# A change to a kernel

A Trainium2 kernel in raw Bass. Each change is traced through the code before it is run; then its result is given, and at the end why.

## The inputs

The reference program's inputs, by name, type and shape:

~~~text
L0_attn_x: float32 [8, 1024, 128]
L0_attn_wq: float32 [128, 128]
L0_attn_wk: float32 [128, 128]
L0_attn_wv: float32 [128, 128]
L0_attn_wgq: float32 [128, 64]
L0_attn_wgk: float32 [128, 64]
L0_attn_wgv: float32 [128, 64]
L0_attn_r_out_w: float32 [64, 128]
L0_attn_gate_local_w: float32 [16, 8]
L0_attn_gate_remote_w: float32 [16, 8]
L0_attn_w_out: float32 [128, 128]
L0_ffn_kernel: bfloat16 [128, 128]
L0_ffn_input_scale: float32 [1]
L0_ffn_kernel_scale: float32 [1]
L0_ffn_bias: bfloat16 [128]
L1_attn_A: float32 [128, 128]
L1_attn_B: float32 [128, 128]
L1_attn_W_in: float32 [128, 128]
L1_attn_b_in: float32 [128]
L1_attn_W_gate: float32 [128, 128]
L1_attn_b_gate: float32 [128]
L1_attn_W_out: float32 [128, 128]
L1_attn_b_out: float32 [128]
L1_ffn_Wr: float32 [128, 8]
L1_ffn_br: float32 [8]
L1_ffn_W1: float32 [8, 128, 512]
L1_ffn_b1: float32 [8, 512]
L1_ffn_W2: float32 [8, 128, 512]
L1_ffn_b2: float32 [8, 512]
L1_ffn_W3: float32 [8, 512, 128]
L1_ffn_b3: float32 [8, 128]
~~~

## The kernel

This version passes the check below. Parts that the changes do not touch are left out, as marked.

~~~python
from contextlib import ExitStack
import concourse.bass as bass
from concourse import mybir
F32 = mybir.dt.float32
BF16 = mybir.dt.bfloat16
F16 = mybir.dt.float16
U32 = mybir.dt.uint32
ALU = mybir.AluOpType
ACT = mybir.ActivationFunctionType
AX = mybir.AxisListType
P = 128
B, S, D = 8, 1024, 128
NJ = S // P
# ... lines 14 to 31 stand in the diff
class Cut:
    def __init__(self, area):
        self.area, self.at = area, 0
    def take(self, n, dt=F32):
        words = n if dt == F32 else (n + 1) // 2
        words += words % 2
        v = self.area[:, self.at:self.at + words]
        self.at += words
        assert self.at <= WORK, self.at
        return v if dt == F32 else v.bitcast(dt)
class Memory:
    pass
class Arrays:
    def __init__(self, aps):
        (self.x, self.wq, self.wk, self.wv, self.wgq, self.wgk, self.wgv, self.r_out_w, self.gate_local_w,
         self.gate_remote_w, self.w_out, self.f_kernel, self.f_sin, self.f_sk, self.f_bias, self.A, self.B,
         self.W_in, self.b_in, self.W_gate, self.b_gate, self.W_out, self.b_out, self.Wr, self.br, self.W1, self.b1,
         self.W2, self.b2, self.W3, self.b3) = aps
def lay_out(nc, ctx):
    def sb(name, shape, dt=F32):
        return ctx.enter_context(nc.sbuf_tensor(name, shape, dt))
    m = Memory()
    m.X = sb("X", [P, NU, D])
# ... lines 55 to 61 left out
    m.Wst = mflat[:, 0:ef]
    m.W3s = mflat[:, ef:2 * ef].rearrange("p (e n) -> p e n", e=E)
    m.stats = sb("stats", [P, NU, 6])
    m.mv = sb("mv", [P, NU, 2])
    m.rstd = sb("rstd", [P, NU])
    m.nhalf = sb("nhalf", [P, NU])
    m.ident = sb("ident", [P, P])
# ... lines 69 to 81 left out
    m.wr = sb("wr", [P, E])
# ... lines 83 to 85 left out
    m.bcol = sb("bcol", [P, 3])
    m.bout = sb("bout", [P, D])
    m.fsc = sb("fsc", [P, 5])
    m.br = sb("br", [P, E])
    m.iota8 = sb("iota8", [P, E])
    m.routp = sb("routp", [LD, D])
    m.w5T = sb("w5T", [P, 6, D])
    m.fk = sb("fk", [P, D], BF16)
    m.fkq = sb("fkq", [P, D], BF16)
    m.fbias = sb("fbias", [P, D], BF16)
# ... lines 96 to 102 stand in the diff
    m.gvx = sb("gvx", [P, B * NC4, 2, 9])
    m.glr = sb("glr", [P, NU, 2 * H])
    m.psum = ctx.enter_context(nc.psum_tensor("psum", [P, 8 * 512], F32))
    m.ps = [m.psum[:, 512 * n:512 * (n + 1)] for n in range(8)]
    return m
def setup(nc, ctx, m, a):
    s_w = ctx.enter_context(nc.semaphore("s_w"))
# ... lines 110 to 112 left out
    m.s_x = [ctx.enter_context(nc.semaphore(f"s_x{j}")) for j in range(NJ)]
# ... lines 114 to 116 left out
    m.b12r = c.take(2 * DFF)[0:E].rearrange("p (n d) -> p n d", n=2)
# ... lines 118 to 120 left out
    def rowb(v):
        return v.rearrange("(o n) -> o n", o=1).broadcast_to([P, v.shape[0]])
    for dst, src in ((m.wq, a.wq), (m.wk, a.wk), (m.wv, a.wv), (m.wgq, a.wgq), (m.wgk, a.wgk), (m.wgv, a.wgv),
                     (m.rout, a.r_out_w), (m.fk, a.f_kernel), (m.wr, a.Wr)):
# ... lines 125 to 144 left out
    with nc.Block() as block:
# ... lines 146 to 151 left out
        def _(act):
            for dst, src in loads:
                act.dma_start(dst, src).then_inc(s_w, 16)
        @block.gpsimd
        def _(e):
            done = [0]
            def step(ins):
                ins.then_inc(s_const, 1)
                done[0] += 1
                e.wait_ge(s_const, done[0])
# ... lines 162 to 180 left out
        def _(e):
            done = [0]
            def step(ins):
                ins.then_inc(s_dve, 1)
                done[0] += 1
                e.wait_ge(s_dve, done[0])
# ... lines 187 to 200 left out
            e.wait_ge(s_w, 16 * len(loads))
# ... lines 202 to 223 left out
        def _(e):
            e.wait_ge(s_const, m.const_ident)
            e.wait_ge(s_w, 16 * len(loads))
# ... lines 227 to 245 left out
MOMENTS = 6
def moments(e, s_step, before, st, mean, ve):
    n = [0]
    def step(ins):
        ins.then_inc(s_step, 1)
        n[0] += 1
        e.wait_ge(s_step, before + n[0])
    m1, q1, m2, q2 = (st[:, :, k] for k in (1, 2, 4, 5))
    step(e.tensor_tensor(mean, m1, m2, ALU.subtract))
    step(e.scalar_tensor_tensor(ve, mean, 0.25, mean, ALU.mult, ALU.mult))
    step(e.tensor_tensor(q1, q1, q2, ALU.add))
    step(e.scalar_tensor_tensor(ve, q1, 1.0 / D, ve, ALU.mult, ALU.add))
    step(e.tensor_tensor(mean, m1, m2, ALU.add))
    e.tensor_scalar(mean, mean, 0.5, None, ALU.mult)
    step(e.tensor_scalar(ve, ve, EPS, None, ALU.add))
    assert n[0] == MOMENTS
def norm_all(nc, ctx, m, a):
    def sem(name):
        return ctx.enter_context(nc.semaphore(name))
    s_st, s_var, s_rs = sem("ln1_stats"), sem("ln1_var"), sem("ln1_rstd")
# ... lines 266 to 271 left out
    with nc.Block() as block:
# ... lines 273 to 319 left out
        def _(e):
            def turn(j, k):
                e.wait_ge(s_xn, j + 1)
                for h in range(2):
                    if not isinstance(j, int) or j >= 2:
                        e.wait_ge(s_cp, 2 * (j - 2) + h + 1)
                    for b in range(HALF):
                        last = e.transpose(m.ps[2 * k + h][:, D * b:D * (b + 1)], xn[k][:, HALF * h + b, :], m.ident[:, :])
                    last.then_inc(s_tr, 1)
# ... lines 329 to 349 left out
def wait(e, semaphore, value):
    if not isinstance(value, int) or value > 0:
        e.wait_ge(semaphore, value)
def skewed(e, front, back, n, peeled=1):
    def body(t):
        front(2 * t + 1, 1)
        back(2 * t, 0)
        front(2 * t + 2, 0)
        back(2 * t + 1, 1)
# ... lines 359 to 366 left out
def local_attention(nc, ctx, m, a):
    def sem(name):
        return ctx.enter_context(nc.semaphore("local_" + name))
    s_xd, s_qkg, s_kt, s_gt, s_qx, s_v, s_vx, s_ones = (sem(n) for n in ("windows", "qkg", "k", "gates", "q", "v", "v_kept", "ones"))
    s_sc, s_sm, s_mx, s_sub, s_exp = (sem(n) for n in ("scores", "masked", "max", "shifted", "exp"))
    s_t, s_ptd, s_pta, s_pv, s_rec, s_o = (sem(n) for n in ("turned", "turned_dve", "turned_act", "pv", "norm", "out"))
# ... lines 373 to 387 left out
    with nc.Block() as block:
# ... lines 389 to 408 left out
        def _(e):
            def turn(i, k):
                e.wait_ge(s_exp, 2 * i + k + 1)
                for r in range(2):
                    if k == 0:
                        wait(e, s_pta if r else s_ptd, 2 * i)
                    else:
                        e.wait_ge(s_pta if r else s_ptd, 2 * i + 1)
                    for b in range(NB):
                        last = e.transpose(bank_t[r][:, P * b:P * b + P],
                                           Pr[:, NB * k + b, 2 * r:2 * r + 2, :].rearrange("p g k -> p (g k)"), m.ident[:, :])
                    last.then_inc(s_t, 1)
# ... lines 421 to 471 left out
        def _(e):
# ... lines 473 to 483 left out
            def front(i, v, var):
# ... lines 485 to 494 left out
                for n in range(4):
                    e.wait_ge(s_sc, 4 * i + n + 1)
                    wait(e, s_exp, 2 * (i - 1))
                    half = slice(2 * (n % 2), 2 * (n % 2) + 2)
# ... lines 499 to 574 left out
def latent_attention(nc, ctx, m, a):
    def sem(name):
        return ctx.enter_context(nc.semaphore("latent_" + name))
    s_gq, s_gqk, s_sc, s_sm, s_mx, s_sub, s_exp = (sem(n) for n in ("q", "q_kept", "scores", "masked", "max", "shifted", "exp"))
    s_t, s_pt, s_pv, s_rec, s_lat, s_t2, s_lt, s_rm, s_gr = (sem(n) for n in ("turned", "turned_kept", "pv", "recip", "normed", "out_turned", "out_kept", "remote", "gated"))
    s_mix, s_t3, s_mt, s_wo, s_x, s_st = (sem(n) for n in ("mixed", "mix_turned", "mix_kept", "projected", "added", "stats"))
# ... lines 581 to 599 left out
    bq, bs, bw, bt, bo, b2, br, b3 = m.ps
    with nc.Block() as block:
        @block.tensor
        def _(e):
# ... lines 604 to 610 left out
            def turn(u, k, j):
                e.wait_ge(s_exp, u + 1)
                wait(e, s_pt, u)
                for n in range(4):
                    last = e.transpose(bt[:, P * n:P * n + P], Pl[k % 2][:, P * n:P * n + P], m.ident[:, :])
                last.then_inc(s_t, 1)
# ... lines 617 to 642 left out
        def _(e):
# ... lines 644 to 659 left out
            def gate(u, k, j):
# ... lines 661 to 665 left out
            def add(u, k, j):
                e.wait_ge(s_wo, u + 1)
                e.tensor_tensor(m.X[:, u, :], m.X[:, u, :], bw[:, 0:D], ALU.add).then_inc(s_x, 1)
            def stat(u, k, j):
                e.wait_ge(s_x, u + 1)
                e.bn_stats(m.stats[:, u, :], m.X[:, u, :]).then_inc(s_st, 1)
# ... lines 672 to 693 left out
        def _(e):
# ... lines 695 to 706 left out
            def keep_out(u, k, j):
                e.wait_ge(s_t2, u + 1)
                wait(e, s_rm, u - 1)
                e.copy(latT[k % 2], b2[0:LD, 0:P]).then_inc(s_lt, 1)
            def keep_mix(u, k, j):
                e.wait_ge(s_t3, u + 1)
                wait(e, s_wo, u - 1)
                e.copy(finT[k % 2], b3[:, 0:P]).then_inc(s_mt, 1)
            pipeline(e, [(0, keep_q), (1, exps), (3, keep_pt), (5, keep_out), (7, keep_mix)], NU, W, 2 * W)
def ffn(nc, ctx, m, a):
    def sem(name):
        return ctx.enter_context(nc.semaphore("ffn_" + name))
    s_mo, s_rs, s_n, s_q, s_t, s_qt, s_y, s_y1, s_y2, s_x, s_st = (
        sem(n) for n in ("moments", "rstd", "normed", "rounded", "turned", "turned_kept", "product", "scaled", "biased", "added", "stats"))
# ... lines 721 to 730 left out
    with nc.Block() as block:
        @block.vector
        def _(e):
            moments(e, s_mo, 0, m.stats[:, :, :], m.mv[:, :, 0], m.mv[:, :, 1])
            e.wait_ge(s_rs, 1)
            per = [0]
            def rounded(i, k, j):
# ... lines 738 to 742 left out
                def step(ins):
                    ins.then_inc(s_n, 1)
                    n[0] += 1
                    e.wait_ge(s_n, FFN_STEPS * i + n[0])
# ... lines 747 to 752 left out
            def stat(i, k, j):
                e.wait_ge(s_x, i + 1)
                for b in range(B):
                    last = e.bn_stats(m.stats[:, B * i + b, :], m.X[:, B * i + b, :])
                last.then_inc(s_st, 1)
            pipeline(e, [(0, rounded), (2, stat)], NJ, 2, 2)
            e.wait_ge(s_st, NJ)
            moments(e, s_mo, MOMENTS, m.stats[:, :, :], m.mv[:, :, 0], m.mv[:, :, 1])
        @block.gpsimd
        def _(e):
            e.wait_ge(s_mo, MOMENTS)
            e.tensor_tensor(m.rstd[:, :], m.mv[:, :, 1], m.nhalf[:, :], ALU.pow).then_inc(s_rs, 1)
            def bias(i, k, j):
                e.wait_ge(s_y1, 2 * i + 2)
                wait(e, s_x, i - 1)
                e.tensor_tensor(y2[k].rearrange("p (b n) -> p b n", b=B), y1[k].rearrange("p (b n) -> p b n", b=B),
                                m.fbias[:, :].rearrange("p (o n) -> p o n", o=1).broadcast_to([P, B, D]), ALU.add).then_inc(s_y2, 1)
                e.wait_ge(s_y2, i + 1)
                x = m.X[:, bass.ds(B * i, B), :]
                e.tensor_tensor(x, x, y2[k].rearrange("p (b n) -> p b n", b=B), ALU.add).then_inc(s_x, 1)
            pipeline(e, [(1, bias)], NJ, 2, 2)
            e.wait_ge(s_mo, 2 * MOMENTS)
            e.tensor_tensor(m.rstd[:, :], m.mv[:, :, 1], m.nhalf[:, :], ALU.pow).then_inc(s_rs, 1)
            e.wait_ge(s_rs, 2)
        @block.tensor
        def _(e):
            def turn(i, k, j):
                e.wait_ge(s_q, i + 1)
                wait(e, s_qt, i - 1)
                for b in range(B):
                    last = e.transpose(m.ps[k][:, :].bitcast(BF16)[:, P * b:P * b + P], qb[k][:, D * b:D * b + D], m.identb[:, :])
                last.then_inc(s_t, 1)
# ... lines 785 to 794 left out
        def _(e):
            def keep(i, k, j):
                e.wait_ge(s_t, i + 1)
                wait(e, s_y, 2 * (i - 1))
                e.copy(qT[k], m.ps[k][:, :].bitcast(BF16)).then_inc(s_qt, 1)
            def scale(i, k, j):
                wait(e, s_y2, i - 1)
                for h in range(2):
                    e.wait_ge(s_y, 2 * i + h + 1)
                    e.activation(y1[k][:, 512 * h:512 * h + 512], m.ps[2 + 2 * k + h][:, :], ACT.Copy, scale=m.fsc[:, 4:5]).then_inc(s_y1, 1)
            pipeline(e, [(0, keep), (1, scale)], NJ, 2, 2)
FFN_STEPS = 10
def split_weights(nc, ctx, m, a):
    s_in = ctx.enter_context(nc.semaphore("experts_loaded"))
    s_w3 = ctx.enter_context(nc.semaphore("experts_down_loaded"))
    s_z = ctx.enter_context(nc.semaphore("b3_zeros"))
    s_hi, s_lo = (ctx.enter_context(nc.semaphore(n)) for n in ("experts_high", "experts_low"))
    st = m.Wst.rearrange("p (e f) -> p e f", e=E)
    with nc.Block() as block:
        @block.sync
        def _(sp):
            sp.dma_start(st, a.W1.rearrange("e d f -> d e f")).then_inc(s_in, 16)
            for c in range(NC4):
                sp.dma_start(m.W3s[:, :, D * c:D * c + D], a.W3[:, P * c:P * c + P, :].rearrange("e p n -> p e n")).then_inc(s_w3, 16)
            sp.wait_ge(s_z, 1)
            for b in range(B):
                sp.dma_start(m.b3bd[E * b:E * (b + 1), D * b:D * (b + 1)], a.b3).then_inc(s_w3, 16)
            sp.wait_ge(s_lo, 1)
            sp.dma_start(st, a.W2.rearrange("e d f -> d e f")).then_inc(s_in, 16)
            sp.wait_ge(s_w3, 16 * (NC4 + B))
        @block.gpsimd
        def _(e):
            e.memset(m.b3bd, 0.0).then_inc(s_z, 1)
        @block.scalar
        def _(e):
            for n, hi in enumerate((m.W1h, m.W2h)):
                e.wait_ge(s_in, 16 * n + 16)
                e.copy(hi, st).then_inc(s_hi, 1)
        @block.vector
        def _(e):
            for n, (hi, lo) in enumerate(((m.W1h, m.W1l), (m.W2h, m.W2l))):
                e.wait_ge(s_hi, n + 1)
                e.tensor_tensor(lo, st, hi, ALU.subtract).then_inc(s_lo, 1)
# ... lines 838 to 866 stand in the diff
    ix = c.take(B * E).bitcast(U32).rearrange("p (b e) -> p b e", b=B)
    ixf = c.take(B * 2).rearrange("p (b e) -> p b e", b=B)
    ws = c.take(B * 2).rearrange("p (b e) -> p b e", b=B)
    eq = [c.take(B * E).rearrange("p (b e) -> p b e", b=B) for _ in range(2)]
    cwp = c.take(P)
    cw = cwp[:, 0:B * E].rearrange("p (b e) -> p b e", b=B)
    cwT = c.take(P)[0:B * E]
# ... lines 874 to 944 stand in the diff
                            e.matmul(bA[ch % 2], m.W1l[:, x, f], xh, start=False, stop=True).then_inc(s_a, 1)
                            wait(e, s_h, two_back(g, ch, fresh))
                            e.matmul(bB[ch % 2], m.W2h[:, x, f], xh, start=True, stop=False)
                            e.matmul(bB[ch % 2], m.W2h[:, x, f], xl, start=False, stop=False)
# ... lines 949 to 1078 stand in the diff
                            e.wait_ge(s_sa, 4 * g_ + ch + 1)
                            wait(e, s_w3, two_back(g_, ch, fresh))
# ... lines 1081 to 1152 stand in the diff
            with e.Fori(0, NJ) as j:
# ... lines 1154 to 1160 stand in the diff
        m = lay_out(nc, ctx)
        m.out = out
        a = Arrays(arrays)
        for stage in stages:
            stage(nc, ctx, m, a)
        if dump:
            dump(nc, ctx, m)
_INS = {"x": "L0_attn_x", "wq": "L0_attn_wq", "wk": "L0_attn_wk", "wv": "L0_attn_wv", "wgq": "L0_attn_wgq",
# ... lines 1169 to 1173 left out
        "Wr": "L1_ffn_Wr", "br": "L1_ffn_br", "W1": "L1_ffn_W1", "b1": "L1_ffn_b1", "W2": "L1_ffn_W2",
# ... lines 1175 to 1190 left out
~~~

## The check

Each version is built for the chip and then run in the instruction-level simulator with its race detector on. The run must end, and the outputs must be finite and agree with the reference within bounds. A version can fail by a data race, a semaphore race, a deadlock, NaN or inf, wrong values, a read of memory that it has not written, or a refusal by the build. The simulator fills memory that was never written with NaN and refuses most reads of bytes that still belong to an earlier tile.

## Change 1, to the kernel above

~~~diff
--- before.py
+++ after.py
@@ -14,18 +14,22 @@
 NU = NJ * B
 H, HD = 16, 8
 HG, HH = 4, 4
+E, DFF = 8, 512
 WIN = 32
 NB = P // WIN
 KW = 2 * WIN
 XW = P + WIN
 LH, LD, NL = 8, 64, 64
 CHUNK = S // NL
-E, DFF = 8, 512
 NC4 = DFF // P
 EPS = 1e-5
 NEG = -1.0e30
 ISQ = float(1.0 / (8.0 ** 0.5))
-STEPS = 8
+STEPS = 7
+FIRST = P - STEPS * 2 * E
+PARTS = 5
+POST_TURN, POST_LOGITS, POST_GAP, POST_SHARES = 5, 9, 12, 14
+KP = 10
 HALF = 4
 N5 = HALF * P
 WORK = 14592
@@ -96,7 +100,7 @@
     m.b12 = sb("b12", [P, 2, NC4, E])
     m.st4 = sb("st4", [P, B, 6])
     m.mv4 = sb("mv4", [P, B, 2])
-    m.tick = sb("tick", [P, 2])
+    m.tick = sb("tick", [P, 8])
     m.rstd4 = sb("rstd4", [P, B])[:, :]
     m.gkbd = sb("gkbd", [LD, B, LH, NL])
     m.b3bd = m.gkbd[:, 0:2, :, :].rearrange("p b h n -> p (b h n)")
@@ -838,29 +842,34 @@
 def scan_and_experts(nc, ctx, m, a):
     def sem(name):
         return ctx.enter_context(nc.semaphore("x_" + name))
-    s_n3, s_t3, s_x3, s_pi, s_in, s_pg, s_g, s_c, s_u = (sem(n) for n in ("normed", "turned", "xT", "in_proj", "inp", "gate_proj", "gate", "carry", "drive"))
+    s_n3, s_t3, s_x3, s_pi, s_in, s_pg, s_g, s_gl, s_c = (
+        sem(n) for n in ("normed", "turned", "xT", "in_proj", "inp", "gate_proj", "gate_tanh", "gate_links", "carry"))
+    s_gc, s_k2, s_cb, s_u = (sem(n) for n in ("gate_moved", "carry_links", "carry_moved", "drive"))
     s_ch, s_th, s_r = (sem(n) for n in ("step_product", "step_tanh", "step_state"))
-    s_a, s_sa, s_b, s_h, s_w3, s_yd = (sem(n) for n in ("up_a", "silu", "up_b", "hidden", "down", "summed"))
-    s_S, s_po, s_xo, s_st, s_mo, s_rs, s_n4, s_t4, s_x4f, s_x4, s_pr, s_lg, s_d, s_w, s_k, s_cw, s_tc, s_ct, s_pb, s_xb = (
-        sem(n) for n in ("states", "out_proj", "residual", "stats4", "moments4", "rstd4", "normed4", "turned4", "xT4", "parts4", "logits_raw",
+    s_a, s_sa, s_b, s_h, s_w3, s_ys, s_yd = (
+        sem(n) for n in ("up_a", "silu", "up_b", "hidden", "down", "weighed", "summed"))
+    s_bo, s_S, s_po, s_xo, s_mo, s_rs, s_n4, s_t4, s_x4f, s_x4, s_pr, s_d, s_w, s_k, s_cw, s_tc, s_ct, s_pb, s_xb = (
+        sem(n) for n in ("out_biased", "states", "out_proj", "residual", "moments4", "rstd4", "normed4", "turned4", "xT4", "parts4",
                          "logits", "gap", "gap_tanh", "chain", "shares", "shares_turned", "shares_kept", "bias_sum", "biased"))
     s_out, s_z, s_tk = sem("written"), sem("zeroed"), sem("tick_zeroed")
     c = Cut(m.work)
     w = B * P
-    n3 = c.take(w).rearrange("p (b d) -> p b d", b=B)
-    x3T = c.take(w)
-    Sx = x3T.rearrange("p (b t) -> p b t", b=B)
-    inp = c.take(w)
-    inpv = inp.rearrange("p (b t) -> p b t", b=B)
+    n4 = c.take(w).rearrange("p (b d) -> p b d", b=B)
+    Sx = c.take(w).rearrange("p (b t) -> p b t", b=B)
     g = c.take(w)
     gv = g.rearrange("p (b t) -> p b t", b=B)
-    tmp = c.take(w)
+    inpN, gN, CN = [m.Wst[:, n * w:(n + 1) * w] for n in range(3)]
+    n3 = c.take(N5).rearrange("p (b d) -> p b d", b=HALF)
+    x3 = c.take(N5)
+    tmp = c.take(N5)
     Cb = c.take(B * (P + 1)).rearrange("p (b t) -> p b t", b=B)
     R = c.take(B * (P + 1)).rearrange("p (b t) -> p b t", b=B)
     x4f = c.take(w)
     x4h, x4l = c.take(w, F16), c.take(w, F16)
-    sa = [c.take(512) for _ in range(2)]
-    hb = [c.take(512) for _ in range(2)]
+    sa = [c.take(N5) for _ in range(2)]
+    hb = [c.take(N5) for _ in range(2)]
+    gT = c.take(N5)
+    yw = c.take(N5)
     th = [c.take(B) for _ in range(2)]
     lg = c.take(B * E).rearrange("p (b e) -> p b e", b=B)
     mx8 = c.take(B * E).rearrange("p (b e) -> p b e", b=B)
@@ -874,71 +883,119 @@
     U = m.psum[:, 0:1024]
     bU, bA, bB, bY, bZ = m.ps[0:2], m.ps[2:4], m.ps[4:6], m.ps[6], m.ps[7]
     AT, BT, WinT, WgT, WoT = (m.w5T[:, n, :] for n in range(5))
-    XR = 2 * MOMENTS
     def rounds(e, round_):
-        round_(0, True, False)
-        with e.Fori(1, NJ) as j:
-            round_(j, True, True)
-        round_(NJ, False, True)
-    def halves(e, j, body, flush):
+        round_(0, True, False, True)
+        with e.Fori(1, NJ - 1) as j:
+            round_(j, True, True, True)
+        round_(NJ - 1, True, True, False)
+        round_(NJ, False, True, False)
+    def halves(e, j, body, flush, ahead):
+        def turn(h, x, fresh, part):
+            body(16 * (j - 1) + 8 * h + x, FIRST + STEPS * (8 * h + x), h, x, fresh, part)
         with e.Fori(0, 2) as h:
-            body(16 * (j - 1) + 8 * h, 16 * j + 8 * h, h, 0, True)
-            with e.Fori(1, E) as x:
-                body(16 * (j - 1) + 8 * h + x, 16 * j + 8 * h + x, h, x, False)
+            written = PARTS if ahead else 1
+            for x in range(written):
+                turn(h, x, x == 0, x if ahead else None)
+            with e.Fori(written, E) as x:
+                turn(h, x, False, None)
             flush(16 * (j - 1) + 8 * h + 7, h)
     def two_back(g, ch, fresh):
         return 4 * g if fresh and ch == 0 else 4 * g + ch - 1
     with nc.Block() as block:
         @block.tensor
         def _(e):
-            def pre(j):
-                wait(e, s_h, 64 * (j - 1))
-                wait(e, s_yd, 16 * (j - 1))
-                e.wait_ge(s_n3, j + 1)
-                for h in range(2):
-                    for b in range(HALF):
-                        last = e.transpose(bA[h][:, P * b:P * b + P], n3[:, HALF * h + b, :], m.ident[:, :])
-                    last.then_inc(s_t3, 1)
-                for h in range(2):
-                    e.wait_ge(s_x3, 2 * j + h + 1)
-                    e.matmul(bB[h], WinT, x3T[:, 512 * h:512 * h + 512], start=True, stop=True).then_inc(s_pi, 1)
-                for h in range(2):
-                    e.wait_ge(s_in, 2 * j + h + 1)
-                    e.matmul(bA[h], WgT, inp[:, 512 * h:512 * h + 512], start=True, stop=True).then_inc(s_pg, 1)
-                for h in range(2):
-                    e.matmul(bU[h], BT, inpv.rearrange("p b t -> p t b")[:, 64 * h:64 * h + 64, :], start=True, stop=True)
-                e.wait_ge(s_c, j + 1)
-                for h in range(2):
-                    last = e.matmul(bU[h], AT, Cb[:, :, 0:P].rearrange("p b t -> p t b")[:, 64 * h:64 * h + 64, :], start=False, stop=True, skip_group_check=True)
-                last.then_inc(s_u, 1)
-            def step(T, t, s):
-                wait(e, s_r, T + s)
-                e.matmul(U[:, bass.ds(B * (t + s), B)], AT, R[:, :, bass.ds(t + s, 1)].rearrange("p b o -> p (b o)"),
+            def turned(q, h):
+                e.wait_ge(s_n3, q + 1)
+                wait(e, s_g, q)
+                for b in range(HALF):
+                    last = e.transpose(bZ[:, P * b:P * b + P], n3[:, b, :], m.ident[:, :])
+                last.then_inc(s_t3, 1)
+            def in_proj(q, h):
+                e.wait_ge(s_x3, q + 1)
+                e.matmul(bZ, WinT, x3, start=True, stop=True).then_inc(s_pi, 1)
+            def gate_proj(q, h):
+                e.wait_ge(s_in, q + 1)
+                e.matmul(bZ, WgT, inpN[:, bass.ds(N5 * h, N5)], start=True, stop=True).then_inc(s_pg, 1)
+            parts = {1: turned, 2: in_proj, 3: gate_proj}
+            def step(j, t):
+                wait(e, s_r, P * j + t)
+                if isinstance(t, int) and t == 0:
+                    e.wait_ge(s_u, j + 1)
+                e.matmul(U[:, bass.ds(B * t, B)], AT, R[:, :, bass.ds(t, 1)].rearrange("p b o -> p (b o)"),
                          start=False, stop=True, skip_group_check=True).then_inc(s_ch, 1)
-            def down(g, x, ch):
+            def start(j, scan, post):
+                if scan:
+                    wait(e, s_th, P * j)
+                    e.wait_ge(s_in, 2 * j + 2)
+                    for h in range(2):
+                        e.matmul(bU[h], BT, inpN.rearrange("p (b t) -> p t b", b=B)[:, 64 * h:64 * h + 64, :], start=True, stop=True)
+                if post:
+                    wait(e, s_h, 64 * (j - 1))
+                    wait(e, s_sa, 64 * (j - 1))
+                    e.wait_ge(s_S, j)
+                    for h in range(2):
+                        for b in range(HALF):
+                            last = e.matmul(bA[h][:, D * b:D * b + D], Sx[:, HALF * h + b, :], WoT, start=True, stop=True)
+                        last.then_inc(s_po, 1)
+                if scan:
+                    e.wait_ge(s_cb, j + 1)
+                    for h in range(2):
+                        last = e.matmul(bU[h], AT, Cb[:, :, 0:P].rearrange("p b t -> p t b")[:, 64 * h:64 * h + 64, :], start=False, stop=True, skip_group_check=True)
+                    last.then_inc(s_u, 1)
+            def turn4(j, h):
+                e.wait_ge(s_n4, 2 * (j - 1) + h + 1)
+                for b in range(HALF):
+                    last = e.transpose(bB[h][:, P * b:P * b + P], n4[:, HALF * h + b, :], m.ident[:, :])
+                last.then_inc(s_t4, 1)
+            def logits(j):
+                e.wait_ge(s_x4f, 2 * j)
+                wait(e, s_g, 2 * j + 2) if not isinstance(j, int) or j < NJ - 1 else e.wait_ge(s_g, 2 * NJ)
+                for b in range(B):
+                    last = e.matmul(bZ[:, E * b:E * b + E], x4f[:, P * b:P * b + P], m.wr[:, :], start=True, stop=True)
+                last.then_inc(s_pr, 1)
+            def turn_shares(j):
+                e.wait_ge(s_cw, j)
+                wait(e, s_ys, 16 * (j - 1))
+                e.transpose(bY[:, 0:P], cwp, m.ident[:, :]).then_inc(s_tc, 1)
+            def bias_sum(j):
+                e.wait_ge(s_ct, j)
+                e.matmul(bY, cwT, m.b3bd[:, 0:N5], start=True, stop=True)
+                e.matmul(bZ, cwT, m.b3bd[:, N5:2 * N5], start=True, stop=True).then_inc(s_pb, 1)
+            def down(g, x, ch, new):
                 e.wait_ge(s_h, 4 * g + ch + 1)
                 if ch == 0:
-                    wait(e, s_yd, g)
-                for n in range(HALF):
-                    last = e.matmul(bY[:, D * n:D * n + D], hb[ch % 2][:, P * n:P * n + P], m.W3s[:, x, D * ch:D * ch + D],
-                                    start=(ch == 0 and n == 0), stop=(ch == NC4 - 1), skip_group_check=True)
+                    if new is not None:
+                        e.wait_ge(s_xb, new)
+                    wait(e, s_ys, g)
+                for b in range(HALF):
+                    last = e.matmul(bY[:, D * b:D * b + D], hb[ch % 2][:, P * b:P * b + P],
+                                    m.W3s[:, bass.ds(x, 1), D * ch:D * ch + D].rearrange("p o n -> p (o n)"),
+                                    start=ch == 0, stop=True, skip_group_check=ch > 0)
                 last.then_inc(s_w3, 1)
-            def round_(j, scan, moe):
-                if scan:
-                    pre(j)
-                def body(g, T, h, x, fresh):
-                    for s in range(STEPS):
-                        if scan:
-                            step(8 * T, 64 * h + 8 * x, s)
+            def round_(j, scan, moe, ahead):
+                start(j, scan, moe)
+                beside = {POST_TURN: lambda: turn4(j, 0), POST_TURN + 1: lambda: turn4(j, 1), POST_LOGITS: lambda: logits(j),
+                          POST_SHARES: lambda: turn_shares(j), FIRST - 1: lambda: bias_sum(j)}
+                for t in range(FIRST):
+                    if scan:
+                        step(j, t)
+                    if moe and t in beside:
+                        beside[t]()
+                def body(g, t, h, x, fresh, part):
+                    for s in range(8):
+                        if scan and s < STEPS:
+                            step(j, t + s)
+                        ch = s // 2
+                        if part in parts and s == 5:
+                            parts[part](2 * (j + 1) + h, h)
                         if not moe:
                             continue
-                        ch = s // 2
                         f = slice(P * ch, P * ch + P)
-                        xh, xl = x4h[:, bass.ds(512 * h, 512)], x4l[:, bass.ds(512 * h, 512)]
+                        xh, xl = x4h[:, bass.ds(N5 * h, N5)], x4l[:, bass.ds(N5 * h, N5)]
                         if s % 2 == 0:
                             if fresh and s == 0:
                                 e.wait_ge(s_x4, j)
-                                e.wait_ge(s_xb, j)
+                                e.wait_ge(s_xo, 2 * j)
                             wait(e, s_sa, two_back(g, ch, fresh))
                             e.matmul(bA[ch % 2], m.W1h[:, x, f], xh, start=True, stop=False)
                             e.matmul(bA[ch % 2], m.W1h[:, x, f], xl, start=False, stop=False)
@@ -949,130 +1006,244 @@
                         else:
                             e.matmul(bB[ch % 2], m.W2l[:, x, f], xh, start=False, stop=True).then_inc(s_b, 1)
                             if ch > 0:
-                                down(g, x, ch - 1)
+                                down(g, x, ch - 1, j if fresh else None)
                             elif not fresh:
-                                down(g - 1, x - 1, NC4 - 1)
+                                down(g - 1, x - 1, NC4 - 1, None)
                 def flush(g, h):
                     if moe:
-                        down(g, E - 1, NC4 - 1)
-                halves(e, j, body, flush)
-                if scan:
-                    post(j)
-            def post(j):
-                wait(e, s_h, 64 * j)
-                wait(e, s_yd, 16 * j)
-                e.wait_ge(s_S, j + 1)
-                for h in range(2):
-                    for b in range(HALF):
-                        last = e.matmul(bA[h][:, D * b:D * b + D], Sx[:, HALF * h + b, :], WoT, start=True, stop=True)
-                    last.then_inc(s_po, 1)
-                e.wait_ge(s_n4, j + 1)
-                for h in range(2):
-                    for b in range(HALF):
-                        last = e.transpose(bB[h][:, P * b:P * b + P], n3[:, HALF * h + b, :], m.ident[:, :])
-                    last.then_inc(s_t4, 1)
-                e.wait_ge(s_x4f, 2 * j + 2)
-                for b in range(B):
-                    last = e.matmul(bZ[:, E * b:E * b + E], x4f[:, P * b:P * b + P], m.wr[:, :], start=True, stop=True)
-                last.then_inc(s_pr, 1)
-                e.wait_ge(s_cw, j + 1)
-                e.transpose(bY[:, 0:P], cwp, m.ident[:, :]).then_inc(s_tc, 1)
-                e.wait_ge(s_ct, j + 1)
-                e.wait_ge(s_xo, 2 * j + 2)
-                for h in range(2):
-                    last = e.matmul(bA[h], cwT, m.b3bd[:, 512 * h:512 * h + 512], start=True, stop=True)
-                last.then_inc(s_pb, 1)
+                        down(g, E - 1, NC4 - 1, None)
+                halves(e, j, body, flush, ahead)
+            for h in range(2):
+                for part in (1, 2, 3):
+                    parts[part](h, h)
             rounds(e, round_)
         @block.scalar
         def _(e):
             e.preload_act_table_set("silu_and_others")
-            def pre(j):
-                for h in range(2):
-                    e.wait_ge(s_t3, 2 * j + h + 1)
-                    if h == 0:
-                        wait(e, s_po, 2 * j)
-                    e.copy(x3T[:, 512 * h:512 * h + 512], bA[h]).then_inc(s_x3, 1)
-                for h in range(2):
-                    e.wait_ge(s_pi, 2 * j + h + 1)
-                    e.activation(inp[:, 512 * h:512 * h + 512], bB[h], ACT.Identity, bias=m.bcol[:, 0:1]).then_inc(s_in, 1)
-                for h in range(2):
-                    e.wait_ge(s_pg, 2 * j + h + 1)
-                    e.activation(g[:, 512 * h:512 * h + 512], bA[h], ACT.Tanh, bias=m.bcol[:, 2:3], scale=0.5).then_inc(s_g, 1)
-            def round_(j, scan, moe):
+            def keep_x(q, h):
+                e.wait_ge(s_t3, q + 1)
+                wait(e, s_pi, q)
+                e.copy(x3, bZ).then_inc(s_x3, 1)
+            def keep_inp(q, h):
+                e.wait_ge(s_pi, q + 1)
+                e.activation(inpN[:, bass.ds(N5 * h, N5)], bZ, ACT.Identity, bias=m.bcol[:, 0:1]).then_inc(s_in, 1)
+            def keep_gate(q, h):
+                e.wait_ge(s_pg, q + 1)
+                wait(e, s_c, q)
+                e.activation(gT, bZ, ACT.Tanh, bias=m.bcol[:, 2:3], scale=0.5).then_inc(s_g, 1)
+            parts = {1: keep_x, 2: keep_inp, 3: keep_gate}
+            def step(j, t, k):
+                e.wait_ge(s_ch, P * j + t + 1)
+                e.activation(th[k], U[:, bass.ds(B * t, B)], ACT.Tanh).then_inc(s_th, 1)
+            def keep4(j, h):
+                e.wait_ge(s_t4, 2 * (j - 1) + h + 1)
+                wait(e, s_pr, j - 1)
+                e.copy(x4f[:, N5 * h:N5 * h + N5], bB[h]).then_inc(s_x4f, 1)
+            def gap(j):
+                e.wait_ge(s_d, j)
+                e.activation(ws[:, :, 0], ws[:, :, 1], ACT.Tanh, scale=0.5).then_inc(s_w, 1)
+            def keep_shares(j):
+                e.wait_ge(s_tc, j)
+                e.copy(cwT, bY[0:B * E, 0:P]).then_inc(s_ct, 1)
+            def round_(j, scan, moe, ahead):
                 if scan:
-                    pre(j)
-                def body(g_, T, h, x, fresh):
-                    for s in range(STEPS):
-                        if scan:
-                            e.wait_ge(s_ch, 8 * T + s + 1)
-                            e.activation(th[s % 2], U[:, bass.ds(B * (64 * h + 8 * x + s), B)], ACT.Tanh).then_inc(s_th, 1)
+                    e.wait_ge(s_c, 2 * j + 2)
+                    wait(e, s_r, P * j)
+                    e.copy(g, gN).then_inc(s_gc, 1)
+                beside = {POST_TURN + 1: lambda: keep4(j, 0), POST_TURN + 2: lambda: keep4(j, 1), POST_GAP: lambda: gap(j),
+                          POST_SHARES + 1: lambda: keep_shares(j)}
+                for t in range(FIRST):
+                    if scan:
+                        step(j, t, t % 2)
+                    if moe and t in beside:
+                        beside[t]()
+                def body(g_, t, h, x, fresh, part):
+                    for s in range(8):
+                        if scan and s < STEPS:
+                            step(j, t + s, s % 2)
                         if moe and s % 2 == 0:
                             ch = s // 2
                             e.wait_ge(s_a, 4 * g_ + ch + 1)
                             wait(e, s_h, two_back(g_, ch, fresh))
                             e.activation(sa[ch % 2], bA[ch % 2], ACT.Silu, bias=m.b12[:, 0, ch, bass.ds(x, 1)]).then_inc(s_sa, 1)
-                halves(e, j, body, lambda g_, h: None)
-                if scan:
-                    post(j)
-            def post(j):
-                for h in range(2):
-                    e.wait_ge(s_t4, 2 * j + h + 1)
-                    e.copy(x4f[:, 512 * h:512 * h + 512], bB[h]).then_inc(s_x4f, 1)
-                e.wait_ge(s_d, j + 1)
-                e.activation(ws[:, :, 0], ws[:, :, 1], ACT.Tanh, scale=0.5).then_inc(s_w, 1)
-                e.wait_ge(s_tc, j + 1)
-                e.copy(cwT, bY[0:B * E, 0:P]).then_inc(s_ct, 1)
+                        if part in parts and s == 7:
+                            parts[part](2 * (j + 1) + h, h)
+                halves(e, j, body, lambda g_, h: None, ahead)
+            for h in range(2):
+                for part in (1, 2, 3):
+                    parts[part](h, h)
             rounds(e, round_)
         @block.gpsimd
         def _(e):
             e.memset(R[:, :, 0:1], 0.0).then_inc(s_z, 1)
             e.memset(Cb[:, :, 0:1], 0.0).then_inc(s_z, 1)
             e.memset(cwp, 0.0).then_inc(s_z, 1)
-            with e.Fori(0, NJ) as j:
-                e.wait_ge(s_mo, MOMENTS * (j + 1))
-                e.tensor_tensor(m.rstd4, m.mv4[:, :, 1], m.nhalf[:, 0:B], ALU.pow).then_inc(s_rs, 1)
+            tick = m.tick[:, 5:8]
+            e.memset(tick, 0.0)
+            e.wait_ge(s_z, 3)
+            def bear():
+                e.tensor_tensor(tick[:, 1:2], tick[:, 0:1], tick[:, 0:1], ALU.add)
+            def gates(q, h):
+                half = bass.ds(N5 * h, N5)
+                e.wait_ge(s_g, q + 1)
+                bear()
+                e.tensor_scalar(gT, gT, 0.5, 0.5, ALU.mult, ALU.add).then_inc(s_gl, 1)
+                e.wait_ge(s_gl, 3 * q + 1)
+                e.tensor_copy(gN[:, half], gT).then_inc(s_gl, 1)
+                e.wait_ge(s_gl, 3 * q + 2)
+                e.tensor_tensor(tmp, gT, inpN[:, half], ALU.mult).then_inc(s_gl, 1)
+                e.wait_ge(s_gl, 3 * q + 3)
+                bear()
+                e.tensor_tensor(CN[:, half], inpN[:, half], tmp, ALU.subtract).then_inc(s_c, 1)
+            def round_(j, scan, moe, ahead):
+                if moe:
+                    e.wait_ge(s_mo, MOMENTS * j)
+                    e.tensor_tensor(m.rstd4, m.mv4[:, :, 1], m.nhalf[:, 0:B], ALU.pow).then_inc(s_rs, 1)
+                if scan:
+                    e.wait_ge(s_n3, 2 * j + 2)
+                    u8 = m.X[:, bass.ds(B * j, B), :]
+                    e.tensor_tensor(u8, u8, m.bout[:, :].rearrange("p (o n) -> p o n", o=1).broadcast_to([P, B, D]), ALU.add).then_inc(s_bo, 1)
+                def summed(g_, h, x):
+                    e.wait_ge(s_ys, g_ + 1)
+                    e.wait_ge(s_xb, j)
+                    e.wait_ge(s_yd, g_) if not isinstance(g_, int) or g_ > 0 else None
+                    bear()
+                    xh = m.X[:, bass.ds(B * (j - 1) + HALF * h, HALF), :]
+                    e.tensor_tensor(xh, xh, yw.rearrange("p (b n) -> p b n", b=HALF), ALU.add).then_inc(s_yd, 1)
+                def body(g_, t, h, x, fresh, part):
+                    if moe and not fresh:
+                        summed(g_ - 1, h, x - 1)
+                    if part == 4:
+                        gates(2 * (j + 1) + h, h)
+                halves(e, j, body, (lambda g_, h: summed(g_, h, E - 1)) if moe else (lambda g_, h: None), ahead)
+            for h in range(2):
+                gates(h, h)
+            rounds(e, round_)
         @block.vector
         def _(e):
             e.wait_ge(s_z, 3)
-            e.memset(m.tick[:, :], 0.0).then_inc(s_tk, 1)
+            e.memset(m.tick[:, 0:5], 0.0).then_inc(s_tk, 1)
             e.wait_ge(s_tk, 1)
-            def pre(j):
-                if isinstance(j, int) and j == 0:
-                    pass
-                else:
-                    wait(e, s_t4, 2 * j)
-                for b in range(B):
-                    u = B * j + b
-                    last = e.tensor_scalar(n3[:, b, :], m.X[:, u, :], m.mv[:, u, 0:1], m.rstd[:, bass.ds(u, 1)], ALU.subtract, ALU.mult)
-                last.then_inc(s_n3, 1)
-                if not isinstance(j, int):
-                    e.tensor_copy(Cb[:, :, 0:1], Cb[:, :, P:P + 1])
-                    e.tensor_copy(R[:, :, 0:1], R[:, :, P:P + 1]).then_inc(s_k, 1)
-                    e.wait_ge(s_k, KP * j)
-                e.wait_ge(s_g, 2 * j + 2)
-                e.tensor_scalar(g, g, 0.5, 0.5, ALU.mult, ALU.add).then_inc(s_k, 1)
-                e.wait_ge(s_k, KP * j + 1)
-                e.tensor_tensor(tmp, g, inp, ALU.mult).then_inc(s_k, 1)
-                e.wait_ge(s_k, KP * j + 2)
-                e.tensor_tensor(Cb[:, :, 1:P + 1], inpv, tmp.rearrange("p (b t) -> p b t", b=B), ALU.subtract).then_inc(s_c, 1)
-            def round_(j, scan, moe):
+            def tick(k=1):
+                e.tensor_copy(m.tick[:, k:k + 1], m.tick[:, 0:1])
+            def normed(j, q, h, b):
+                u = B * j + HALF * h + b
+                if b == 0:
+                    wait(e, s_t3, q)
+                last = e.tensor_scalar(n3[:, b, :], m.X[:, u, :], m.mv[:, u, 0:1], m.rstd[:, bass.ds(u, 1)], ALU.subtract, ALU.mult)
+                if b == HALF - 1:
+                    last.then_inc(s_n3, 1)
+            def step(j, t, k):
+                e.wait_ge(s_th, P * j + t + 1)
+                if isinstance(t, int) and t == 0:
+                    e.wait_ge(s_gc, j + 1)
+                e.tensor_tensor(R[:, :, bass.ds(t + 1, 1)].rearrange("p b o -> p (b o)"), th[k],
+                                gv[:, :, bass.ds(t, 1)].rearrange("p b o -> p (b o)"), ALU.mult).then_inc(s_r, 1)
+            def start(j, scan, post):
+                if post:
+                    e.wait_ge(s_r, P * j)
+                    wait(e, s_po, 2 * (j - 1))
+                    wait(e, s_cb, j)
+                    e.tensor_tensor(Sx, R[:, :, 1:P + 1], Cb[:, :, 1:P + 1], ALU.add).then_inc(s_S, 1)
                 if scan:
-                    pre(j)
-                def summed(g_, h, x):
+                    if post:
+                        e.tensor_copy(Cb[:, :, 0:1], Cb[:, :, P:P + 1])
+                        e.tensor_copy(R[:, :, 0:1], R[:, :, P:P + 1]).then_inc(s_k2, 1)
+                        e.wait_ge(s_k2, j)
+                        e.wait_ge(s_S, j)
+                    e.wait_ge(s_c, 2 * j + 2)
+                    e.tensor_copy(Cb[:, :, 1:P + 1], CN.rearrange("p (b t) -> p b t", b=B)).then_inc(s_cb, 1)
+                if post:
+                    e.wait_ge(s_bo, j)
+                    for h in range(2):
+                        e.wait_ge(s_po, 2 * (j - 1) + h + 1)
+                        xh = m.X[:, bass.ds(B * (j - 1) + HALF * h, HALF), :]
+                        e.tensor_tensor(xh, xh, bA[h].rearrange("p (b n) -> p b n", b=HALF), ALU.add).then_inc(s_xo, 1)
+            def ending(j):
+                n = [0]
+                iota = m.iota8[:, :].rearrange("p (o n) -> p o n", o=1).broadcast_to([P, B, E])
+                def link(ins):
+                    ins.then_inc(s_k, 1)
+                    n[0] += 1
+                    e.wait_ge(s_k, KP * (j - 1) + n[0])
+                def stat(h):
+                    e.wait_ge(s_xo, 2 * (j - 1) + h + 1)
+                    tick(2 + h)
+                    for b in range(HALF * h, HALF * h + HALF):
+                        last = e.bn_stats(m.st4[:, b, :], m.X[:, B * (j - 1) + b, :])
+                    if h:
+                        link(last)
+                def norm4(h):
+                    if h == 0:
+                        e.wait_ge(s_rs, j)
+                    for b in range(HALF * h, HALF * h + HALF):
+                        last = e.tensor_scalar(n4[:, b, :], m.X[:, B * (j - 1) + b, :], m.mv4[:, b, 0:1], m.rstd4[:, b:b + 1], ALU.subtract, ALU.mult)
+                    last.then_inc(s_n4, 1)
+                def split_high():
+                    e.wait_ge(s_x4f, 2 * j)
+                    link(e.tensor_copy(x4h, x4f))
+                def split_low():
+                    e.tensor_tensor(x4l, x4f, x4h, ALU.subtract).then_inc(s_x4, 1)
+                def best():
+                    e.wait_ge(s_pr, j)
+                    link(e.tensor_tensor(lg, bZ[:, 0:B * E].rearrange("p (b e) -> p b e", b=B),
+                                         m.br[:, :].rearrange("p (o n) -> p o n", o=1).broadcast_to([P, B, E]), ALU.add))
+                    tick()
+                    for b in range(B):
+                        last = e.max(mx8[:, b, :], lg[:, b, :])
+                    link(last)
+                def which():
+                    e.tensor_tensor(ws[:, :, 1], mx8[:, :, 0], mx8[:, :, 1], ALU.subtract).then_inc(s_d, 1)
+                    for b in range(B):
+                        last = e.max_index(ix[:, b, :], mx8[:, b, :], lg[:, b, :])
+                    link(last)
+                def match():
+                    link(e.tensor_copy(ixf, ix[:, :, 0:2]))
+                    for k in range(2):
+                        last = e.tensor_tensor(eq[k], iota, ixf[:, :, k:k + 1].broadcast_to([P, B, E]), ALU.is_equal)
+                    link(last)
+                def shares():
+                    e.wait_ge(s_w, j)
+                    link(e.tensor_scalar(ws[:, :, 1], ws[:, :, 0], -0.5, 0.5, ALU.mult, ALU.add))
+                    link(e.tensor_scalar(ws[:, :, 0], ws[:, :, 0], 0.5, 0.5, ALU.mult, ALU.add))
+                    for k in range(2):
+                        last = e.tensor_tensor(eq[k], eq[k], ws[:, :, k:k + 1].broadcast_to([P, B, E]), ALU.mult)
+                    link(last)
+                    wait(e, s_tc, j - 1)
+                    e.tensor_tensor(cw, eq[0], eq[1], ALU.add).then_inc(s_cw, 1)
+                    assert n[0] == KP, n[0]
+                return {0: lambda: stat(0), 1: lambda: stat(1),
+                        2: lambda: moments(e, s_mo, MOMENTS * (j - 1), m.st4[:, :, :], m.mv4[:, :, 0], m.mv4[:, :, 1]),
+                        3: lambda: norm4(0), 4: lambda: norm4(1), POST_TURN + 3: split_high, POST_LOGITS: split_low,
+                        POST_LOGITS + 1: best, POST_GAP - 1: which, POST_GAP: match, POST_GAP + 1: shares}
+            def round_(j, scan, moe, ahead):
+                start(j, scan, moe)
+                beside = ending(j) if moe else {}
+                for t in range(FIRST):
+                    if scan:
+                        step(j, t, t % 2)
+                    if t in beside:
+                        beside[t]()
+                if moe:
+                    e.wait_ge(s_pb, j)
+                    for h in range(2):
+                        xh = m.X[:, bass.ds(B * (j - 1) + HALF * h, HALF), :]
+                        last = e.tensor_tensor(xh, xh, (bY, bZ)[h].rearrange("p (b n) -> p b n", b=HALF), ALU.add)
+                    last.then_inc(s_xb, 1)
+                    e.wait_ge(s_cw, j)
+                    tick(4)
+                def weighed(g_, h, x):
                     e.wait_ge(s_w3, 4 * g_ + 4)
-                    for n in range(HALF):
-                        u = B * (j - 1) + HALF * h + n
-                        last = e.scalar_tensor_tensor(m.X[:, u, :], bY[:, D * n:D * n + D],
-                                                      cw[:, HALF * h + n, bass.ds(x, 1)], m.X[:, u, :],
-                                                      ALU.mult, ALU.add)
-                    last.then_inc(s_yd, 1)
-                def body(g_, T, h, x, fresh):
-                    for s in range(STEPS):
-                        if scan:
-                            t = 64 * h + 8 * x + s
-                            e.wait_ge(s_th, 8 * T + s + 1)
-                            e.tensor_tensor(R[:, :, bass.ds(t + 1, 1)].rearrange("p b o -> p (b o)"), th[s % 2],
-                                            gv[:, :, bass.ds(t, 1)].rearrange("p b o -> p (b o)"), ALU.mult).then_inc(s_r, 1)
+                    wait(e, s_yd, g_)
+                    share = cw[:, bass.ds(HALF * h, HALF), bass.ds(x, 1)].broadcast_to([P, HALF, D])
+                    e.tensor_tensor(yw.rearrange("p (b n) -> p b n", b=HALF), bY.rearrange("p (b n) -> p b n", b=HALF), share,
+                                    ALU.mult).then_inc(s_ys, 1)
+                def body(g_, t, h, x, fresh, part):
+                    for s in range(8):
+                        if scan and s < STEPS:
+                            step(j, t + s, s % 2)
+                        if part == 0 and s % 2 == 0:
+                            normed(j + 1, 2 * (j + 1) + h, h, s // 2)
                         if moe and s % 2 == 1:
                             ch = s // 2
                             e.wait_ge(s_b, 4 * g_ + ch + 1)
@@ -1081,72 +1252,11 @@
                             e.scalar_tensor_tensor(hb[ch % 2], bB[ch % 2], m.b12[:, 1, ch, bass.ds(x, 1)], sa[ch % 2],
                                                    ALU.add, ALU.mult).then_inc(s_h, 1)
                         if moe and s == 2 and not fresh:
-                            summed(g_ - 1, h, x - 1)
-                halves(e, j, body, (lambda g_, h: summed(g_, h, E - 1)) if moe else (lambda g_, h: None))
-                if scan:
-                    post(j)
-            def post(j):
-                u8 = m.X[:, bass.ds(B * j, B), :]
-                e.wait_ge(s_r, P * (j + 1))
-                e.tensor_tensor(Sx, R[:, :, 1:P + 1], Cb[:, :, 1:P + 1], ALU.add).then_inc(s_S, 1)
-                for h in range(2):
-                    e.wait_ge(s_po, 2 * j + h + 1)
-                    xh = m.X[:, bass.ds(B * j + HALF * h, HALF), :]
-                    e.tensor_tensor(xh, xh, bA[h].rearrange("p (b n) -> p b n", b=HALF), ALU.add).then_inc(s_xo, 1)
-                e.wait_ge(s_xo, 2 * j + 2)
-                k = [KP * j + 2]
-                def step(ins):
-                    ins.then_inc(s_k, 1)
-                    k[0] += 1
-                    e.wait_ge(s_k, k[0])
-                def tick():
-                    e.tensor_copy(m.tick[:, 1:2], m.tick[:, 0:1])
-                step(e.tensor_tensor(u8, u8, m.bout[:, :].rearrange("p (o n) -> p o n", o=1).broadcast_to([P, B, D]), ALU.add))
-                tick()
-                for b in range(B):
-                    last = e.bn_stats(m.st4[:, b, :], m.X[:, B * j + b, :])
-                step(last)
-                moments(e, s_mo, MOMENTS * j, m.st4[:, :, :], m.mv4[:, :, 0], m.mv4[:, :, 1])
-                e.wait_ge(s_rs, j + 1)
-                e.wait_ge(s_t3, 2 * j + 2)
-                for b in range(B):
-                    last = e.tensor_scalar(n3[:, b, :], m.X[:, B * j + b, :], m.mv4[:, b, 0:1], m.rstd4[:, b:b + 1], ALU.subtract, ALU.mult)
-                last.then_inc(s_n4, 1)
-                e.wait_ge(s_x4f, 2 * j + 2)
-                step(e.tensor_copy(x4h, x4f))
-                e.tensor_tensor(x4l, x4f, x4h, ALU.subtract).then_inc(s_x4, 1)
-                e.wait_ge(s_pr, j + 1)
-                step(e.tensor_tensor(lg, bZ[:, 0:B * E].rearrange("p (b e) -> p b e", b=B),
-                                     m.br[:, :].rearrange("p (o n) -> p o n", o=1).broadcast_to([P, B, E]), ALU.add))
-                tick()
-                for b in range(B):
-                    last = e.max(mx8[:, b, :], lg[:, b, :])
-                step(last)
-                tick()
-                for b in range(B):
-                    last = e.max_index(ix[:, b, :], mx8[:, b, :], lg[:, b, :])
-                step(last)
-                e.tensor_tensor(ws[:, :, 1], mx8[:, :, 0], mx8[:, :, 1], ALU.subtract).then_inc(s_d, 1)
-                step(e.tensor_copy(ixf, ix[:, :, 0:2]))
-                for n in range(2):
-                    last = e.tensor_tensor(eq[n], m.iota8[:, :].rearrange("p (o n) -> p o n", o=1).broadcast_to([P, B, E]),
-                                           ixf[:, :, n:n + 1].broadcast_to([P, B, E]), ALU.is_equal)
-                step(last)
-                e.wait_ge(s_w, j + 1)
-                step(e.tensor_scalar(ws[:, :, 1], ws[:, :, 0], -0.5, 0.5, ALU.mult, ALU.add))
-                step(e.tensor_scalar(ws[:, :, 0], ws[:, :, 0], 0.5, 0.5, ALU.mult, ALU.add))
-                for n in range(2):
-                    last = e.tensor_tensor(eq[n], eq[n], ws[:, :, n:n + 1].broadcast_to([P, B, E]), ALU.mult)
-                step(last)
-                e.tensor_tensor(cw, eq[0], eq[1], ALU.add).then_inc(s_cw, 1)
-                e.wait_ge(s_pb, j + 1)
-                for h in range(2):
-                    xh = m.X[:, bass.ds(B * j + HALF * h, HALF), :]
-                    last = e.tensor_tensor(xh, xh, bA[h].rearrange("p (b n) -> p b n", b=HALF), ALU.add)
-                last.then_inc(s_xb, 1)
-                e.wait_ge(s_xb, j + 1)
-                e.wait_ge(s_cw, j + 1)
-                assert not isinstance(j, int) or k[0] == KP * j + KP - 1
+                            weighed(g_ - 1, h, x - 1)
+                halves(e, j, body, (lambda g_, h: weighed(g_, h, E - 1)) if moe else (lambda g_, h: None), ahead)
+            for h in range(2):
+                for b in range(HALF):
+                    normed(0, h, h, b)
             rounds(e, round_)
         @block.sync
         def _(e):
@@ -1154,7 +1264,6 @@
                 e.wait_ge(s_yd, 16 * (j + 1))
                 e.dma_start(m.out[:, bass.ds(P * j, P), :].rearrange("b p f -> p b f"), m.X[:, bass.ds(B * j, B), :]).then_inc(s_out, 16)
             e.wait_ge(s_out, 16 * NJ)
-KP = 14
 STAGES = (setup, norm_all, local_attention, latent_attention, ffn, split_weights, scan_and_experts)
 def mixer_moe(nc, arrays, out, stages=STAGES, dump=None):
     with ExitStack() as ctx:
~~~

### Trace

1. The hunks in order.
 - Constants: `E, DFF` moves up, `STEPS` goes 8 to 7, and `FIRST`, `PARTS`, `POST_*` and `KP` = 10 are new.
 - `m.tick` grows from 2 to 8 columns.
 - Scratch: `n4`, `Sx`, `g`, half-width `n3`, `x3`, `tmp`, `gT` and `yw`; `inpN`, `gN`, `CN` lie in `m.Wst`. New semaphores include `s_gl`, `s_gc`, `s_k2`, `s_cb`, `s_ys`, `s_bo`.
 - PE: the projections move to `bZ` and run a round ahead, the router runs beside the first 16 scan steps, `bias_sum` goes to `bY`/`bZ`, and `down` gets new start flags.
 - ACT: the keep parts are spread, and `g` is copied from `gN`.
 - GpSimd: `bear`, `gates`, the `m.bout` add and the `summed` add.
 - DVE: `start`, `ending`, `weighed`, `normed`.
 - The old `KP = 14` is removed.

2. Counts. `FIRST` = 128 - 7*16 = 16. The sixteen bodies take 7 steps each: the first starts at 16, the ninth at 72, the last at 121 and ends at 127. So `s_r` reaches 128 per round. Links in `ending`: stat 1, split_high 1, best 2, which 1, match 2, shares 3, total 10 = `KP`. Both counts close.

3. Space, in words of the work area: n4, Sx, g 3072; n3, x3, tmp 1536; Cb and R 2064; x4f 1024; x4h and x4l 1024; sa and hb 2048; gT and yw 1024; about 620 for the small ones. The total is near 12,410, below 14592. `Wst` is `0:ef` and is viewed as `(e f)` with 8*512 = 4096 words; three times 1024 fits.

4. Does `bZ` lose data between its users? `turned(q)` waits `s_n3` at q+1 and `s_g` at q. In round j the DVE reads `bZ` for the bias sum before its part 0 increments `s_n3`, so the bias read is covered. `logits(j)` waits `s_g` at 2j+2, reached by the projections of round j-1; for j = 8 it waits 16. `bias_sum` waits `s_ct`, which follows `s_tc` and `s_cw`, and `s_cw` follows the DVE's read of the logits. Closed.

5. Can a half be overwritten in `Wst`? `keep_inp(q)` writes `inpN` in round j; ACT waited `s_c` at 2j+2 at the round's start, so GpSimd has finished with the old half, and `s_pi` comes after the PE's BT matmuls. `gates` writes `gN` after `s_g`, which ACT raises after `e.copy(g, gN)`. `CN` is read by the DVE before `normed`, and `s_n3` leads to `s_g`. Closed.

6. Are the additions to X ordered? The `m.bout` add on block j waits `s_n3` at 2j+2, after its normed reads. The DVE residual add waits `s_bo` at j. The bias add follows `s_pb`, and `summed` waits `s_xb` at j and its own `s_yd` at g_. `weighed` waits `s_yd` before rewriting `yw`. The store waits `s_yd` at 16(j+1). Closed.

7. Does a wait cycle exist? In round 0, DVE part 0 raises `s_n3` to 3, PE part 1 turns, ACT copies at s = 7, and parts 2 and 3 follow. `gates` runs at part 4 with `s_g` at 3. In round 1 DVE waits `s_c` at 4, already given in round 0. `down` waits `s_xb`, which DVE gives before its body; that needs only `s_pb`, issued at t = 15. No cycle.

8. GpSimd's new tick cells. The lines are:
 `e.memset(cwp, 0.0).then_inc(s_z, 1)`, `e.memset(tick, 0.0)`, `e.wait_ge(s_z, 3)`.
 Does the wait cover the tick memset? Three increments come from the R, Cb and cwp memsets, all issued before it. The tick memset carries none, so `s_z` = 3 can hold while it is in flight. The next GpSimd engine instruction is in `gates(0, 0)`: `e.wait_ge(s_g, q + 1)` and then `bear()`, reading `tick[:, 0:1]`.

9. Does `s_g` = 1 imply the memset? It comes from ACT after `s_pg`, PE after `s_in`, back to `s_n3` from the DVE, which waited only `s_z` at 3. No link contains a GpSimd increment made after the tick memset. The first is `s_gl`, raised after `bear` has read. The read therefore follows a write on the same engine with no semaphore between. The Trainium skill (GPSIMD Engine Reference) says completion gates only what waits on the semaphore and does not hold back the next Pool instruction; its stale-read warning is for partitions of a different core, and here each core reads its own. The chip may thus be harmless, but that page gives no completion order for a detector to use. The DVE counterpart is written with `.then_inc(s_tk, 1)` and `e.wait_ge(s_tk, 1)`, and same-engine reads of fresh results elsewhere (`step`, `link`, `s_y2`, `s_gl`) have such waits. This pair is unordered by semaphores.

10. `down` in `bY`. Old: `start=(ch == 0 and n == 0)`. New: `start=ch == 0` for each b of 0..3, all in one 2 KiB bank. By the Trainium skill's PSUM page, a first matmul clears the written bits of the entire bank in the quadrants it writes, while data stays. After ch 0 only columns 384:512 (b = 3) have their bits set.
 - At ch 1, b = 0 with start False finds clear bits and overwrites, and so do b = 1 and b = 2; b = 3 adds. Channels 2 and 3 then add everywhere.
 - The chunk ch 0 of the down projection is lost for three of four batch blocks in every expert. Outputs stay finite but wrong. `skip_group_check` changes no bits.

11. Other start flags: `bA`, the turns and `logits` write each column range once, so cleared bits cost nothing. U gets one start per bank, then AT adds and single steps, with no new start before the next round. Those close.

12. Weighing. Two faults stand. The dropped ch 0 sums are certain by the written-bit rule but show only in values from round 1 on. The unordered tick memset and read lie at the beginning of this stage, before any expert, and the race detector would meet them first if it treats same-engine reads as needing a semaphore, as the code's habit indicates. Forecast: a data race on `m.tick[:, 5:6]`, with wrong values from `down` as the next candidate.

Verdict before the run: it fails with a data race (chance of passing: 9 in 100).

### Result

The version failed with a data race.

~~~text
RaceCondition: Single-core race (core 0)
READ(tick) without proper synchronization with prior op WRITE(tick) which is Pool instruction #440, but this READ is only synchronized with Pool instructions through #439.
Prior Instruction I-11078 :  PL Memset out=[dt.float32@tick_set+5:[[8, 128], [1, 3]]] mode=Const constant=0 
Current Instruction I-11081 :  PL TensorTensor wait:S[x_gate_tanh]>=1 out=[dt.float32@tick_set+6:[[8, 128], [1, 1]]] in=[dt.float32@tick_set+5:[[8, 128], [1, 1]], dt.float32@tick_set+5:[[8, 128], [1, 1]]] op=AluOpType.add 
~~~

## Trying a fix

Steps 8 and 9 found it: `Memset` #440 clears `tick`, Pool is synchronized through #439, the counted `cwp` memset, and `bear()` reads column 5 after `x_gate_tanh` 1. A counted fourth increment supplies the order. The `down` flags of step 10 are mended too.

~~~diff
--- before.py
+++ after.py
@@ -971,5 +971,5 @@
                     last = e.matmul(bY[:, D * b:D * b + D], hb[ch % 2][:, P * b:P * b + P],
                                     m.W3s[:, bass.ds(x, 1), D * ch:D * ch + D].rearrange("p o n -> p (o n)"),
-                                    start=ch == 0, stop=True, skip_group_check=ch > 0)
+                                    start=(ch == 0 and b == 0), stop=True, skip_group_check=True)
                 last.then_inc(s_w3, 1)
             def round_(j, scan, moe, ahead):
@@ -1080,6 +1080,6 @@
             e.memset(cwp, 0.0).then_inc(s_z, 1)
             tick = m.tick[:, 5:8]
-            e.memset(tick, 0.0)
-            e.wait_ge(s_z, 3)
+            e.memset(tick, 0.0).then_inc(s_z, 1)
+            e.wait_ge(s_z, 4)
             def bear():
                 e.tensor_tensor(tick[:, 1:2], tick[:, 0:1], tick[:, 0:1], ALU.add)
@@ -1122,5 +1122,5 @@
         @block.vector
         def _(e):
-            e.wait_ge(s_z, 3)
+            e.wait_ge(s_z, 4)
             e.memset(m.tick[:, 0:5], 0.0).then_inc(s_tk, 1)
             e.wait_ge(s_tk, 1)
~~~

Both waits on `s_z` now count all four memsets, so every `bear()` reads a finished cell and no increment is left uncounted. One start per expert clears the `bY` bits once, so every channel is kept. No space changes. The remaining risk is a later race hidden by the first, such as the repeated writes of the same tick cell by `bear()` in `summed` and `gates`. Chance of passing: 72 in 100.

The patched version failed with a data race.

~~~text
RaceCondition: Single-core race (core 0)
WRITE(tick) without proper synchronization with prior op WRITE(tick) which is Pool instruction #474, but this WRITE is only synchronized with Pool instructions through #473.
Prior Instruction I-11230 :  PL TensorTensor wait:S[x_summed]>=R[Pool_tmp_11218] out=[dt.float32@tick_set+6:[[8, 128], [1, 1]]] in=[dt.float32@tick_set+5:[[8, 128], [1, 1]], dt.float32@tick_set+5:[[8, 128], [1, 1]]] op=AluOpType.add 
Current Instruction I-11241 :  PL TensorTensor wait:S[x_gate_tanh]>=R[Pool_tmp_11238] out=[dt.float32@tick_set+6:[[8, 128], [1, 1]]] in=[dt.float32@tick_set+5:[[8, 128], [1, 1]], dt.float32@tick_set+5:[[8, 128], [1, 1]]] op=AluOpType.add 
~~~

### A second try, on top of the first

The first fault is gone: the run passes the `tick` memset and meets a race that it hid. Prior #474 is the `bear()` of `summed`, waiting on `x_summed`; the current write is the first `bear()` of `gates`, waiting on `x_gate_tanh`. Both write column 6. At part 4, `body` calls `summed` for x = 3 and then `gates`. The wait on `s_g` follows ACT's part 3, which requires no increment after that `bear()`, so Pool is covered only through #473. The change gave both functions one scratch cell. Either a wait or a second cell would do; column 7 is zeroed and unused, so `summed` gets it. Within `summed`, `s_yd` at g_ covers its previous write. Within `gates`, `s_gl` at 3q+3 covers the first, and `keep_gate` waiting on `s_c` at q covers the second.

~~~diff
--- before.py
+++ after.py
@@ -1082,6 +1082,6 @@
             e.memset(tick, 0.0).then_inc(s_z, 1)
             e.wait_ge(s_z, 4)
-            def bear():
-                e.tensor_tensor(tick[:, 1:2], tick[:, 0:1], tick[:, 0:1], ALU.add)
+            def bear(k=1):
+                e.tensor_tensor(tick[:, k:k + 1], tick[:, 0:1], tick[:, 0:1], ALU.add)
             def gates(q, h):
                 half = bass.ds(N5 * h, N5)
@@ -1108,5 +1108,5 @@
                     e.wait_ge(s_xb, j)
                     e.wait_ge(s_yd, g_) if not isinstance(g_, int) or g_ > 0 else None
-                    bear()
+                    bear(2)
                     xh = m.X[:, bass.ds(B * (j - 1) + HALF * h, HALF), :]
                     e.tensor_tensor(xh, xh, yw.rearrange("p (b n) -> p b n", b=HALF), ALU.add).then_inc(s_yd, 1)
~~~

After the memset, column 6 is now written only by `gates` and column 7 only by `summed`, and each chain of writes is closed by waits already present. No semaphore count changes, and `m.tick` already has eight columns, so neither a deadlock nor a space fault is added. What remains is a later race or a wrong value not yet reached, since the run stopped in an early round with expert work. Chance of passing: 83 in 100.

The patched version passed the check.

The run confirms that `tick` no longer races and that the whole version ends with correct values; it was not run on a chip. The counted memset and the separate columns cure both races by real order and by disjoint cells, and give up no overlap of the change. No run reached `down` with the `start` flags of change 1, so their part rests on the written-bit rule. No other printed place needs mending.

## Why change 1 failed

The messages set the rule for Pool: a read or a write needs synchronization with the prior write of its bytes, even on the same engine. Before the change Pool wrote no tick cell in this stage, and the DVE's tick memset was counted by `s_tk`. `down` had one start per bank, `start=(ch == 0 and n == 0)`.

The separate columns also part the second `bear()` of `gates` from the next one in `summed`. By the printed waits that pair was unordered too: after that `bear()`, `s_c` is next waited on only at the next gate or at the start of the next round, and `summed` runs before either (no run showed it).

A third fault lay in `down`. By the Trainium skill's PSUM page a start clears the written bits of the bank in the quadrants written, not the data, so a later matmul without a start overwrites where the bit is clear.

On a chip. The two tick races would likely do no harm: the operands start at partition 0, so each Q7 core reads what it wrote, and the printed code never uses the sum. The start flags would give wrong sums.

The trace in hindsight. The forecast was right. Steps 8 and 9 decided it: the memset has no increment, and the chain behind `s_g` adds none. The result settles the doubt in step 12 about whether same-engine reads need a semaphore.

Step 11 is false in "write each column range once" for `bA`: the up projection writes the full bank three times (`W1h` twice, `W1l` once) under one start, which is harmless.

The fault of step 10 was not reached by the first run. Four starts in the bank of `bY` leave only the bits of b = 3 set, so ch 0 is lost for three blocks by the PSUM page.

The trace missed the repeated write of one tick column by `bear()`, in `summed` and then in `gates`, which the second run showed.

To carry over. For each write that a change adds on an engine other than PE, and whose bytes are next read or rewritten in the same `Block` with no barrier between, find an increment made by it, or by a later compute instruction or a drain of its engine, that this read or rewrite has waited for, even on the same engine (where an explicit drain between the two serves too). Dummy writes need this too; cells of their own spare it only between different writes, not from one run of a write to its next. Where several column ranges of one PSUM bank accumulate side by side in the same quadrants, only the first matmul issued there may have a start.
